# A change to a kernel

A Trainium2 kernel in raw Bass. Each change is traced through the code before it is run; then its result is given, and at the end why.

## The inputs

From the reference program:

~~~python
kernel_name = 'mk_gnn_resnorm_d2_gnn_r8_3ee653'
~~~

The reference program's inputs, by name, type and shape:

~~~text
x: float32 [6250, 64]
src: int32 [200000]
dst: int32 [200000]
edge_type_32: int32 [200000]
edge_weight: float32 [200000]
L0_gnn_weight: float32 [4, 64, 64]
L0_gnn_w_comp: float32 [32, 4]
L0_gnn_bias: float32 [64]
L1_gnn_W: float32 [64, 64]
L1_gnn_b: float32 [64]
~~~

## The kernel

This version passes the check below. Parts that the changes do not touch are left out, as marked.

~~~python
import concourse.bass as bass
from concourse import mybir
from contextlib import ExitStack
N = 6250
E = 200000
D = 64
R = 32
B = 4
P = 128
CH = 8
U = 3
WIN = 44
# ... lines 13 to 19 left out
TURNS = -(-BLOCKS // TURN)
STEPS = (ITERS + 1) * U
TILES = -(-N // P)
WB = 107
NPAD = TILES * P + max(WIN, WB)
BATCH_TILES = (7, 7, 7, 7, 7, 6, 4, 4)
BATCHES = len(BATCH_TILES)
BATCH = max(BATCH_TILES)
FIRST_TILE = [sum(BATCH_TILES[:b]) for b in range(BATCHES + 1)]
HALF = B // 2
EXTRA = -(-N // WIN)
DENSE = U * CH
QUAD = 4
QUADS = CH // QUAD
QUARTERS = U * QUADS
DENSE_CHUNKS = ITERS * DENSE
SPREAD = 7
LANE = P // QUAD
LEAST = 91
BLK = TILES * WB
KEYS = TILES * SPREAD
REACH = SPREAD - 1
OWN = SPREAD - 2
OVER = 4
DENSE_OF = [range(s * CH, s * CH + CH) for s in range(U)]
PAIRS = DENSE // 2
NODES_OF = [OWN] * (DENSE - 1) + [SPREAD]
LAST_BANK = (DENSE - 1) % 4
ROUND = 12582912.0
TURNED_AT = (11, 20, 29, 39, 48, 56, 61)
FIRST_APPLIED = TURNED_AT[0]
FIRST_REGULAR = 5
FIRST_STEPS = FIRST_REGULAR * U
TWO_HOTS = (5, 8, 12)
FIRST_KEYS_AT = (2, 4, 10)
LATER_KEYS_AT = (12, 21, 30, 40, 49)
KEY_PIECES = [(0, 1), (1, 4), (5, 10)] + [(15 + 10 * m, 10) for m in range(5)]
# ... lines 57 to 63 stand in the diff
FREED_BY = [min(b for b in range(BATCHES) if FIRST_TILE[b + 1] * P >= (v + 1) * SLOT) for v in range(EARLY_SLOTS)]
BANKS = 4
FETCHES = 4
MIXED_UNTIL = FIRST_REGULAR
FETCH_UNTIL = TURNED_AT[1] + 2
FETCHED = [i for i in range(FETCHES, FETCH_UNTIL) if i % FETCHES == FETCHES - 1]
FETCHED_ROWS = (24, 40, 32, 32)
REGISTERS = 16
NEAR = 4
KEPT = 8
GATHERED_BEHIND = {2: 5, 4: 8, 6: 9}
KEPT_FROM = ITERS * U - 5
def batches_done(b):
    return sum(at <= b for at in TURNED_AT)
def tiles_done(b):
    return FIRST_TILE[batches_done(b)]
def first_hots():
    found, unit = {}, 0
    for step in range(2, FIRST_STEPS):
        found[step] = list(range(unit, unit + (2 if step in TWO_HOTS else 1)))
        unit = found[step][-1] + 1
    assert unit == FIRST_STEPS + 1
    return found
def apart(blocks):
    return [blocks[n] for m in range(0, len(blocks), 4) for n in (m + 1, m + 3, m, m + 2) if n < len(blocks)]
LATE = (3, 6, 12, 15, 18, 27)
NORMS_OF_Y = ((0, 1), (2, 3), (4, 5), (6,), (7,))
def plan_visits():
    steps, waiting = {}, []
    for i in range(ITERS):
        last = max([e for e in QUOTA if TURNED_AT[e] + 2 <= i], default=0)
        if last and i == TURNED_AT[last] + 2:
            seen = 0 if last == 1 else OPEN[last - 1]
            of_entered = [(b, k, k + 1, k == batches_done(b) > 0) for b in apart(range(seen, OPEN[last])) for k in range(batches_done(b), last + 1)]
            of_seen = [(b, last, last + 1, False) for b in apart(range(seen))]
            waiting = of_entered + waiting + of_seen if last >= AHEAD_FROM else waiting + of_seen + of_entered
        for s in range(U):
            n = QUOTA[last][s] if last else 0
# ... lines 102 to 105 left out
    for b in apart(range(TURNED_AT[-1])) + apart(range(TURNED_AT[-1], ITERS)):
# ... lines 107 to 114 left out
    at = {unit[0]: unit for unit in high}
    return steps, late, low + of_two + [at[b] for b in (OPEN[-2] + 1, OPEN[-2], *apart(range(OPEN[-2] + 2, TURNED_AT[-1])), *apart(range(TURNED_AT[-1], ITERS)))]
VISITS, LEFT_OVER, REST = plan_visits()
UNITS = [unit for step in range(ITERS * U) for unit in VISITS[step]] + LEFT_OVER + REST
BEGUN = [sum(len(VISITS[m]) for m in range(n)) for n in range(ITERS * U + 1)]
REST_AT = len(UNITS) - len(REST)
LATE_AT = BEGUN[-1]
UNIT_WORDS = [(FIRST_TILE[end] - FIRST_TILE[k] + bool(with_partial)) * WB for _, k, end, with_partial in UNITS]
# ... lines 123 to 135 left out
COMPLETES = [max(n for n, (b, _, _, _) in enumerate(REST) if b < at) for at in TURNED_AT]
# ... lines 137 to 149 left out
assert len(TURNED_AT) == BATCHES - 1 and sum(n for _, n in KEY_PIECES) == ITERS
assert (B * SPREAD) <= LANE and TAIL <= QUAD and N - 1 + WB <= NPAD
LAST = N - (TILES - 1) * P
def gnn_two_layers(nc, x, src, dst, etype, eweight, w0, w_comp, bias0, w1, bias1, out):
# ... lines 154 to 163 left out
    partial_table = nc.dram_tensor("partial_table", (ITERS * P, WB), f32, kind="Internal").ap()
# ... lines 165 to 168 left out
    with ctx:
# ... lines 170 to 282 left out
        partials = sb("partials", [P, 2, WB])
# ... lines 284 to 292 left out
        def tile_of(u, t):
            return slots[slot_of[u]][:, t * WB:(t + 1) * WB]
# ... lines 295 to 303 left out
        def partial_of(u):
            return slots[slot_of[u]][:, UNIT_WORDS[u] - WB:UNIT_WORDS[u]]
        slot_of, used_last, loads_of, loads_until, free_at = [], [], [0] * len(slots), [], {}
        for u, (b, k, end, with_partial) in enumerate(UNITS):
            if u < BEGUN[-1]:
                step = next(n for n in range(ITERS * U) if BEGUN[n + 1] > u)
                opened = max(e for e in QUOTA if TURNED_AT[e] + 2 <= step // U)
                v = u % sum(freed_by <= opened for freed_by in FREED_BY)
            else:
                v = (EARLY_SLOTS + u - BEGUN[-1]) % SLOTS
            assert UNIT_WORDS[u] <= (SLOT if v < EARLY_SLOTS else LATE_SLOT)
            slot_of.append(v)
            used_last.append(free_at.get(v))
            free_at[v] = u
            loads_of[v] += 32 if with_partial else 16
            loads_until.append(loads_of[v])
        step_of_unit = [step for step in range(ITERS * U) for _ in VISITS[step]]
        loads_at, loads_begun = {step: [] for step in range(ITERS * U)}, 0
        for u in range(BEGUN[-1]):
            freed = (TURNED_AT[FREED_BY[slot_of[u]]] + 1) * U + 1 if used_last[u] is None else step_of_unit[used_last[u]]
            loads_begun = max(loads_begun, freed + 1, step_of_unit[u] - 2, UNITS[u][0] * U + 3 * U)
            assert loads_begun <= step_of_unit[u]
            loads_at[loads_begun].append(u)
        TOGETHER = BATCH * max(len(of) for of in NORMS_OF_Y)
        stats = sb("stats", [P, TOGETHER, 6])
        mean = sb("mean", [P, TOGETHER])
        half_diff = sb("half_diff", [P, TOGETHER])
        var_eps = sb("var_eps", [P, TOGETHER])
        std = sb("std", [P, TOGETHER])
        rstd = sb("rstd", [P, TOGETHER])
        neg_mean_rstd = sb("neg_mean_rstd", [P, TOGETHER])
        inv_deg = sb("inv_deg", [P, TILES])
        deg_scratch = sb("deg_scratch", [P, TILES])
        types_ps = pb("types_ps", [P, 512])
        coefs_ps = pb("coefs_ps", [P, 512])
        turn_ps = [types_ps, coefs_ps]
        partial_ps = coefs_ps[:, 64:64 + WB]
        dve_ps = pb("dve_ps", [P, 512])
        type_of_row = dve_ps[:, 0:1]
        win_iota = dve_ps[:, R:R + WIN]
        key_words = dve_ps[:, R + WIN:R + WIN + KEYS]
        key_iota = key_words.bitcast(f16).rearrange("p (v t) -> p v t", t=2)
        coef_w = dve_ps[:, 420:420 + CH * B].rearrange("p (c b) -> p c b", b=B)
        w_now_words = dve_ps[:, 460:460 + 3 * DENSE // 2].bitcast(i32)
        w_now = dve_ps[:, 460:460 + 3 * DENSE // 2].bitcast(bf16).rearrange("p (w j) -> p w j", w=3)
        key_now = dve_ps[:, 496:496 + QUADS]
# ... lines 350 to 359 stand in the diff
        y_ps = [window_ps, parts_ps]
        x_loaded = sem("x_loaded")
        params_loaded = sem("params_loaded")
        dst_loaded = sem("dst_loaded")
        consts_ready = sem("consts_ready")
        pool_step = sem("pool_step")
        params_zeroed = sem("params_zeroed")
        diag_ready = sem("diag_ready")
        bases_spread = sem("bases_spread")
        passes_ready = sem("passes_ready")
        start_step = sem("start_step")
        bases_read = sem("bases_read")
        base_ready = sem("base_ready")
        base_again = sem("base_again")
        rows_loaded = {a: sem(f"rows_loaded{a}") for a in (SRC, DST, WEIGHT)}
        rows_are_float = {a: sem(f"rows_are_float{a}") for a in (SRC, DST)}
        types_loaded = [sem(f"types_loaded{r}") for r in range(2)]
        type_step = sem("type_step")
        wc_step = sem("wc_step")
        wc_ready = sem("wc_ready")
        sources_ready = sem("sources_ready")
        first_rows_loaded = sem("first_rows_loaded")
        weights_ready = sem("weights_ready")
        acc_zeroed = sem("acc_zeroed")
        rows_turned = sem("rows_turned")
        edges_ready = sem("edges_ready")
        idx_ready = sem("idx_ready")
        gathers_begun = sem("gathers_begun")
        gathers_paced = sem("gathers_paced")
        counts_reset = sem("counts_reset")
        passes_begun = sem("passes_begun")
        rows_gathered = [sem(f"rows_gathered{s}") for s in range(U)]
        rows_listed = sem("rows_listed")
        bytes_listed = sem("bytes_listed")
        rows_fetched = [sem(f"rows_fetched{r}") for r in range(2)]
        types_hot = sem("types_hot")
        coefs_ready = sem("coefs_ready")
# ... lines 397 to 400 left out
        window_added = sem("window_added")
# ... lines 402 to 457 left out
        unit_read = sem("unit_read")
        unit_added = sem("unit_added")
# ... lines 460 to 475 left out
        FREE = 2 * U + 1
# ... lines 477 to 483 left out
        ALL_SUMMED = STEPS + FREE
# ... lines 485 to 487 left out
        START_BANKS = [dense_ps[0][:, :], node_ps[:, :], parts_ps[:, :], window_ps[:, 400:512]]
        def slot_is_free(step):
            return step + FREE - (U - 1)
# ... lines 491 to 496 left out
        def turned_before(h):
            return sum(at < h for at in TURNED_AT)
# ... lines 499 to 524 left out
        def load_unit(queue, u):
            b, k, end, with_partial = UNITS[u]
            v = slot_of[u]
            if used_last[u] is not None:
                queue.wait_ge(unit_read, used_last[u] + 1)
            elif v < EARLY_SLOTS:
                queue.wait_ge(x1_normed, FREED_BY[v] + 1)
            elif v < EARLY_SLOTS + n_room_slots:
                held = ITERS - 2
                queue.wait_ge(block_applied, held + 1)
                queue.wait_ge(blocks_stored[held % 2], 16 * (held // 2 + 1) + 16)
            else:
                queue.wait_ge(dense_summed, ALL_HOTS)
            queue.wait_ge(blocks_stored[b % 2], 16 * (b // 2 + 1) + 16)
            queue.dma_start(slots[v][:, 0:(FIRST_TILE[end] - FIRST_TILE[k]) * WB],
                         block_table[b * P:(b + 1) * P, FIRST_TILE[k] * WB:FIRST_TILE[end] * WB]).then_inc(unit_loaded[v], 16)
            if with_partial:
                queue.wait_ge(partials_stored[b % 2], 16 * (b // 2 + 1))
                queue.dma_start(partial_of(u), partial_table[b * P:(b + 1) * P, :]).then_inc(unit_loaded[v], 16)
        @block.sync
        def _(sp):
# ... lines 546 to 577 left out
            def fetch_rows(i):
# ... lines 579 to 582 left out
                if v == 0 and n:
                    sp.wait_ge(rows_read, FETCHED[n - 1] * U + U + FREE)
                first = sum(FETCHED_ROWS[:v])
                for r in range(first, first + FETCHED_ROWS[v], REGISTERS):
                    end = min(r + REGISTERS, first + FETCHED_ROWS[v])
                    _, found = nc.values_load_multi_w_load_instructions(
                        listed_rows[n:n + 1, r:end], engines=[mybir.EngineType.SP], min_val=0, max_val=(N - 1) * D * 4,
                        skip_runtime_bounds_check_because="sources are rows of x, as the reference takes them")
                    for p, at in zip(range(r, end), found):
                        sp.dma_start(fetched_rows[p:p + 1, :].bitcast(u8), x_bytes[:, bass.ds(at, D * 4)]).then_inc(rows_fetched[n % 2], 16)
            x_bytes = x.rearrange("(a n) f -> a (n f)", a=1).bitcast(u8)
            whole_types = etype[0:ITERS * U * CH * P].rearrange("(i q c e) -> i q c e", q=QUARTERS, c=4, e=P)
            last_types = etype[ITERS * U * CH * P:CHUNKS * P].rearrange("(c e) -> c e", e=P)
            def load_types(k, i, r):
                sp.wait_ge(types_hot, (k * (ITERS + 1) + i) * U + 1)
                for c in range(4):
                    rows = whole_types[bass.ds(i, 1), :, c, :].rearrange("i q e -> (i q) e").unsqueeze(0).to_broadcast([R, QUARTERS, P])
                    sp.dma_start(type_rows[R * c:R * c + R, r, :, :], rows).then_inc(types_loaded[r], 16)
            def load_last_types(k, r):
                sp.wait_ge(types_hot, (k * (ITERS + 1) + ITERS) * U + 1)
                for c in range(TAIL):
                    sp.dma_start(type_rows[R * c:R * c + R, r, 0, :], last_types[c:c + 1, :].to_broadcast([R, P])).then_inc(types_loaded[r], 16)
                sp.sem_inc(types_loaded[r], TYPE_LOADS - 16 * TAIL)
            def store_block(b, h):
                done = tiles_done(h)
                sp.wait_ge(chunk_copied, b * DENSE + DENSE + FREE_BANKS)
                sp.dma_start(block_table[bass.ds(b * P, P), done * WB:BLK],
                             blocks_out[:, h % 2, done:TILES, :].rearrange("p h w -> p (h w)")).then_inc(blocks_stored[h % 2], 16)
            def store_partial(b, h):
                sp.wait_ge(partial_taken, b + 1)
                sp.dma_start(partial_table[bass.ds(b * P, P), :], partials[:, h % 2, :]).then_inc(partials_stored[h % 2], 16)
            with sp.If(early == 1):
                list_rows()
                for i in range(2):
                    load_types(0, i, i)
                sp.wait_ge(bytes_listed, 1)
                for i in range(FIRST_REGULAR):
                    load_types(0, i + 2, i % 2)
# ... lines 621 to 626 stand in the diff
                        load_last_types(0, i % 2)
                    fetch_rows(i)
                    if tiles_done(i - 1):
                        store_partial(i - 1, i - 1)
                    if i == ITERS - 1:
                        for u in range(LATE_AT, LATE_AT + n_room_slots):
                            load_unit(sp, u)
                    store_block(i, i)
                for u in range(LATE_AT + n_room_slots, LATE_AT + SLOTS):
                    load_unit(sp, u)
                store_partial(ITERS - 1, ITERS - 1)
                for u in range(LATE_AT + SLOTS, len(UNITS)):
                    load_unit(sp, u)
            with sp.If(early == 0):
                with sp.Fori(0, passes) as k:
                    for i in range(2):
                        load_types(k, i, i)
                    with sp.Fori(0, ITERS // 2 - 1) as m:
                        for r in range(2):
                            load_types(k, m * 2 + (r + 2), r)
                    load_types(k, ITERS - 1, 0)
                    load_last_types(k, 1)
                sp.sem_inc(room_free, 1)
            sp.wait_ge(y_normed, BATCHES)
            sp.dma_start(out[FIRST_TILE[-2] * P:(TILES - 1) * P, :].rearrange("(t p) f -> p t f", p=P),
                         h_nodes[:, FIRST_TILE[-2]:TILES - 1, :]).then_inc(y_stored, 16)
            for p0, p1 in even(LAST):
                sp.dma_start(out[(TILES - 1) * P + p0:(TILES - 1) * P + p1, :], h_nodes[p0:p1, TILES - 1, :]).then_inc(y_stored, 16)
            sp.wait_ge(y_stored, 16 * (BATCHES + 2))
        @block.gpsimd
        def _(pool):
            nc.gpsimd.memset(ones[:, 0:P], 1.0).then_inc(pool_step, 1)
            nc.gpsimd.memset(ident[:, :], 0.0).then_inc(pool_step, 1)
            pool.wait_ge(pool_step, 2)
            nc.gpsimd.affine_select(out=ident[:, :], in_=ident[:, :], compare_op=ALU.not_equal, fill=1.0, base=0,
                                    pattern=[[-1, P]], channel_multiplier=1).then_inc(consts_ready, 1)
# ... lines 663 to 710 left out
            def reset_counts(kk):
                pool.wait_ge(group_summed, kk * STEPS + FREE)
# ... lines 713 to 762 left out
        def _(act):
# ... lines 764 to 805 left out
            for n, (bank, (i0, i1)) in enumerate(zip(START_BANKS, START_ITERS)):
                act.wait_ge(starts_spread, n + 1 if n < len(START_ITERS) - 1 else n + 2)
                nc.scalar.copy(starts[:, i0:i1, :], bank[:, 0:(i1 - i0) * DENSE].rearrange("p (i j) -> p i j", j=DENSE))
            nc.scalar.copy(tail_starts[:, :], window_ps[:, 508:508 + TAIL]).then_inc(starts_copied, 1)
# ... lines 810 to 818 left out
            def copy_part(step, q, count):
                act.wait_ge(rows_read, step + 1 + FREE)
                act.wait_ge(group_summed, step - 1 + FREE)
# ... lines 822 to 837 left out
            def copy_self(b, part, bank):
# ... lines 839 to 841 left out
                nc.scalar.copy(acc1[0:D, (FIRST_TILE[b] + t0) * P:(FIRST_TILE[b] + t1) * P],
                               bank[0:D, 0:(t1 - t0) * P]).then_inc(self_added, 1)
# ... lines 844 to 853 left out
            def begin_block(b, u, h):
# ... lines 855 to 858 left out
                nc.scalar.copy(blocks_out[:, h % 2, :, LEAST:WB], zero[:, 0:1].unsqueeze(2).to_broadcast([P, TILES, WB - LEAST])).then_inc(tail_zeroed, 1)
            def offsets_of(b, s):
                _, found = nc.values_load_multi_w_load_instructions(
                    offsets[0:1, b, DENSE_OF[s].start:DENSE_OF[s].stop], engines=[mybir.EngineType.Activation], min_val=0, max_val=WB - SPREAD,
                    skip_runtime_bounds_check_because="take_starts limits every offset to 0 to WB - SPREAD")
# ... lines 864 to 868 left out
                act.wait_ge(dense_summed, n + 1 + FREE_HOTS)
                act.wait_ge(chunk_copied, n + FREE_BANKS)
                nodes = max(NODES_OF[j], REACH)
                nc.scalar.copy(blocks_out[:, h % 2, :, bass.ds(offset, nodes)],
                               dense_ps[j % 4][:, 0:nodes * TILES].rearrange("p (w h) -> p h w", h=TILES)).then_inc(chunk_copied, 1)
            def copy_unit(b, h, s):
                for j, offset in zip(DENSE_OF[s], offsets_of(b, s)):
                    copy_chunk(b, h, j, offset)
            with act.If(early == 1):
                def index(step):
                    if step < ITERS * U:
                        index_group(rows_read, step, step, step % U, CH, 1)
                    else:
                        index_group(rows_read, step, step, 0, TAIL, U)
                for step in range(2, FIRST_STEPS):
                    copy_part(step - 2, step % 2, 1)
                    index(step + 1)
                    if step >= U:
                        for unit in first_hots()[step - 1]:
                            b, s = divmod(unit, U)
                            if s == 0:
                                begin_block(b, b // 2, b)
                            copy_unit(b, b, s)
                for i in range(FIRST_REGULAR, ITERS):
                    turned = TURNED_AT.index(i - 1) if i - 1 in TURNED_AT else None
                    for s in range(U):
                        if s == 0:
                            begin_block(i, i // 2, i)
                        if turned is not None and s == 1:
                            act.wait_ge(norm_ready, turned + 1)
                        if turned is not None and s == 2:
                            clear_upper(turned)
                        for j, offset in zip(DENSE_OF[s], offsets_of(i, s)):
                            copy_chunk(i, i, j, offset)
                            v = j - DENSE_OF[s].start
                            if turned is not None and s == 2 and v == 0:
                                copy_self(turned, 0, parts_ps)
# ... lines 906 to 913 stand in the diff
                                    last.then_inc(x1_normed, 1)
                        if turned is not None and s == 1:
                            store_x1(turned)
                        if turned is not None and s == 2:
                            copy_self(turned, 1, parts_ps)
                    if i in TURNED_AT:
                        take_root(0, TURNED_AT.index(i))
                copy_part(ITERS * U - 2, 1, 1)
                copy_part(ITERS * U - 1, 0, 1)
                copy_part(ITERS * U, 1, U)
                take_root(0, BATCHES - 1)
                store_x1(BATCHES - 1)
                clear_upper(BATCHES - 1)
                for part, bank in enumerate((parts_ps, window_ps)):
                    copy_self(BATCHES - 1, part, bank)
                for n, of in enumerate(NORMS_OF_Y[:-1]):
                    take_root(1, n)
                    for b in of:
                        normalise_all(1, b)
                        store_y(b)
                take_root(1, len(NORMS_OF_Y) - 1)
            with act.If(early == 0):
                with act.Fori(0, passes) as k:
                    with act.Fori(0, ITERS) as i:
                        with act.If(k * ITERS + i > 0):
                            for s in range(U):
                                index_group(group_summed, k * STEPS + i * U + s, i * U + s, s, CH, 1)
                    index_group(group_summed, k * STEPS + ITERS * U, ITERS * U, 0, TAIL, U)
                for b in range(BATCHES):
                    take_root(0, b)
                    if b < BATCHES - 1:
                        normalise_all(0, b)
                    store_x1(b)
                    clear_upper(b)
                    for part in range(2):
                        copy_self(b, part, sums_ps[1 + part])
                with act.Fori(0, passes) as k:
# ... lines 951 to 962 left out
        def _(pe):
            pe.sem_inc(group_summed, FREE)
            pe.sem_inc(rows_read, FREE)
# ... lines 966 to 998 left out
            for h in range(2):
                n = P if h == 0 else GROUPS - 1 - P
                at = P * h
                for k in range(QUADS):
                    firsts = first_lanes[0:n, h, QUAD * k:QUAD * k + QUAD, :].rearrange("p c l -> p (c l)")
                    nc.tensor.matmul(window_ps[:, k * GROUPS + at:k * GROUPS + at + n], firsts, ident[0:n, 0:n], start=True, stop=True)
            n, at = GROUPS - P, GROUPS - 1
            nc.tensor.matmul(window_ps[0:TAIL * LANE, at:at + 1], first_lanes[0:n, 1, CH - TAIL:CH, :].rearrange("p c l -> p (c l)"),
# ... lines 1007 to 1014 left out
            for n, (bank, (i0, i1)) in enumerate(zip(START_BANKS, START_ITERS)):
# ... lines 1016 to 1019 left out
                nc.tensor.matmul(bank[:, 0:(i1 - i0) * DENSE], ident[:, 0:1].to_broadcast([P, P]),
                                 dests[:, i0 * DENSE:i1 * DENSE], start=True, stop=True).then_inc(starts_spread, 1)
            nc.tensor.matmul(window_ps[:, 508:508 + TAIL], ident[:, 0:1].to_broadcast([P, P]),
# ... lines 1023 to 1030 left out
            def look_up_coefs(step, s, chunks, count, halves=None):
                pe.wait_ge(types_hot, step + 1 + FREE_TYPES)
                pe.wait_ge(coefs_weighted, step + 1)
                for h in halves or range(-(-chunks // 4)):
                    n = min(4, chunks - 4 * h)
                    for w in range(3):
                        last = nc.tensor.matmul(coefs_ps[:, 4 * h * B:(4 * h + n) * B], type_hot[0:n * R, s, h, :],
# ... lines 1038 to 1074 left out
            def place_parts(step, q, chunks, count, part=None):
# ... lines 1076 to 1078 left out
                pe.wait_ge(window_added, step + FREE)
                for k in part or range(quads):
                    for h in range(2):
                        last = nc.tensor.matmul(window_ps[D * h:D * h + D, 0:HALF * WIN], parts[:, q, k, :],
# ... lines 1083 to 1100 left out
            def sum_group(layer, step, s, q, use, chunks, count):
                pe.wait_ge(rows_gathered[s], use)
                pe.wait_ge(factors_ready, step + 2)
                pe.wait_ge(window_added, slot_is_free(step))
# ... lines 1105 to 1127 left out
            def transform(layer, b, bank):
                for t in range(BATCH_TILES[b]):
                    cols = slice((FIRST_TILE[b] + t) * P, (FIRST_TILE[b] + t + 1) * P)
                    if layer == 0:
                        to = bank[:, t * D:(t + 1) * D]
                        for c in range(HALF):
                            last = nc.tensor.matmul(to, acc0[:, c, cols], w0_sb[:, c, :], start=(c == 0), stop=(c == HALF - 1))
                    else:
                        last = nc.tensor.matmul(bank[:, t * (D + 1):(t + 1) * (D + 1)], acc1[0:D + 1, cols], w1_deg[:, :], start=True, stop=True)
                last.then_inc(nodes_out, 1)
            def turn_x1(b, part, bank, first):
                t0, t1 = halves_of(b)[part]
                pe.wait_ge(x1_normed, b + 1)
                for t in range(t0, t1):
                    last = nc.tensor.transpose(bank[0:D, (t - t0) * P:(t - t0 + 1) * P], x_nodes[:, FIRST_TILE[b] + t, first:first + D], ident[:, :])
                last.then_inc(x1_turned, 1)
            def sum_unit_of_block(u, to):
                b, k, end, with_partial = UNITS[u]
                v = slot_of[u]
                pe.wait_ge(unit_loaded[v], loads_until[u])
                if with_partial:
                    nc.tensor.matmul(to, ident[:, :], partial_of(u), start=True, stop=False, skip_group_check=True)
                tiles = FIRST_TILE[end] - FIRST_TILE[k]
                for t in range(tiles):
                    side = t % 2 * D
                    last = nc.tensor.matmul(to[side:side + D, :], x_nodes[:, FIRST_TILE[k] + t, 1:D + 1], tile_of(u, t),
                                            start=(not with_partial and t < 2), stop=(t >= tiles - 2), skip_group_check=True)
                last.then_inc(unit_read, 1)
            def visit_late(u):
# ... lines 1157 to 1160 left out
                if g >= BANKS:
                    pe.wait_ge(unit_added, sum(LATE_RUNS[g - BANKS]))
# ... lines 1163 to 1165 left out
                for m in range(n):
                    pe.wait_ge(unit_loaded[slot_of[u + m]], loads_until[u + m])
                    if UNITS[u + m][3]:
                        nc.tensor.matmul(to[:, m, 0:WB], ident[:, :], partial_of(u + m), start=not begun, stop=False, skip_group_check=True)
                        begun = True
                tiles = FIRST_TILE[end] - FIRST_TILE[k]
                for t in range(tiles):
                    side = t % 2 * D
                    last = nc.tensor.matmul(to[side:side + D, :, 0:WB], x_nodes[:, FIRST_TILE[k] + t, 1:D + 1], of_blocks[:, :, t * WB:(t + 1) * WB],
                                            start=(not begun and t < 2), stop=(t >= tiles - 2), skip_group_check=True)
                last.then_inc(unit_read, n)
            def use_coefs(step):
                pe.wait_ge(coefs_weighted, step + 1)
                if BEGUN[step]:
                    pe.wait_ge(unit_added, BEGUN[step])
            def transform_near(b):
                bank = y_ps[b % 2]
# ... lines 1183 to 1185 left out
                if b < BATCHES - 1:
                    pe.wait_ge(unit_added, REST_AT + 1 + COMPLETES[b])
                else:
                    pe.wait_ge(unit_added, len(UNITS))
# ... lines 1190 to 1192 left out
                for t in range(BATCH_TILES[b]):
                    cols = slice((FIRST_TILE[b] + t) * P, (FIRST_TILE[b] + t + 1) * P)
                    last = nc.tensor.matmul(bank[:, t * (D + 1):(t + 1) * (D + 1)], acc1[:, cols], w1_twice[:, :], start=True, stop=True)
                last.then_inc(nodes_out, 1)
            with pe.If(early == 1):
# ... lines 1198 to 1216 left out
                        place(*of_last, step % 2, [v - 5])
                pe.wait_ge(counts_reset, 1)
                pe.wait_ge(starts_copied, 1)
                pe.wait_ge(overs_read, 1)
                pe.wait_ge(no_node_zeroed, 1)
                look_up(0, 0)
                look_up(0, 1)
                for step in range(2, FIRST_STEPS):
                    i, s = divmod(step, U)
                    b, t = divmod(step - 2, U)
                    sum_rows(b, t, step % 2)
                    if step > 2:
                        for unit in first_hots()[step - 1]:
                            sum_unit(unit // U, unit // U, unit % U)
                    place(b, t, step % 2)
                    look_up(i, s)
                for i in range(FIRST_REGULAR, ITERS):
                    turns = TURNED_AT.index(i) if i in TURNED_AT else None
                    turned = TURNED_AT.index(i - 1) if i - 1 in TURNED_AT else None
                    taken = turned_before(i - 1)
                    for s in range(U):
                        step = i * U + s
                        j0, of_last = DENSE_OF[s].start, divmod(step - 2, U)
                        mixed = i < MIXED_UNTIL
                        for j in range(j0, j0 + (1 if mixed else 2)):
                            sum_chunk(i, i, j)
                        if taken and s == 0:
                            pe.wait_ge(self_added, 2 * taken)
                        if turns is not None and s == 1:
                            pe.wait_ge(nodes_read, turns + 1)
                        if turned is not None and s == 2:
                            pe.wait_ge(self_added, 2 * turned + 1)
                        if mixed:
                            for v in range(CH - 1):
                                between(i, s, v)
                                sum_chunk(i, i, j0 + v + 1)
                        else:
                            sum_rows(*of_last, step % 2)
                            for j in range(j0 + 2, j0 + 5):
                                sum_chunk(i, i, j)
                            place(*of_last, step % 2)
                            for j in range(j0 + 5, j0 + CH):
                                sum_chunk(i, i, j)
                        use_coefs(step)
                        if s == 2 and tiles_done(i - 1):
                            pe.wait_ge(partial_taken, i)
                        if s == 1 and tiles_done(i - 1):
                            apply_block(i - 1, i - 1)
                        for u in range(BEGUN[step], BEGUN[step + 1]):
                            sum_unit_of_block(u, visit_ps[u - BEGUN[step]])
                        if mixed:
                            look_up_coefs(step, s, CH, 1, [1])
                        else:
                            look_up(i, s)
                        if turns is not None and s == 0:
                            pe.wait_ge(window_added, (i - 1) * U + 1 + FREE)
                            transform(0, turns, parts_ps)
                        if turned is not None and s > 0:
                            turn_x1(turned, s - 1, parts_ps, 1)
                use_coefs(ITERS * U)
                apply_block(ITERS - 1, ITERS - 1)
                look_up_coefs(ITERS * U, 0, TAIL, U)
                sum_rows(ITERS - 1, 1, 1)
                place(ITERS - 1, 1, 1)
                late = [LATE_AT] + [LATE_AT + n for n in LATE]
                for u in range(late[0], late[1]):
                    visit_late(u)
                sum_rows(ITERS - 1, 2, 0)
                for u in range(late[1], late[2]):
                    visit_late(u)
                place(ITERS - 1, 2, 0)
                for u in range(late[2], late[3]):
                    visit_late(u)
                sum_parts(ITERS * U, 0, 1, ITERS * WHOLE + 16 * TAIL, TAIL, U)
                for u in range(late[3], late[4]):
                    visit_late(u)
                place_parts(ITERS * U, 1, TAIL, U)
                for u in range(late[4], late[5]):
                    visit_late(u)
                pe.wait_ge(window_added, ALL_SUMMED)
                transform(0, BATCHES - 1, window_ps)
                for u in range(late[5], late[6]):
                    visit_late(u)
                turn_x1(BATCHES - 1, 0, parts_ps, 1)
                turn_x1(BATCHES - 1, 1, window_ps, 1)
                pe.wait_ge(partial_taken, ITERS)
                pe.wait_ge(coefs_weighted, ITERS * U + 1 + U)
                for u in range(REST_AT, len(UNITS)):
                    visit_late(u)
                    if u - REST_AT == OVER_AT:
                        sum_over()
                    if u - REST_AT == TAIL_AT:
                        sum_tail()
                    if u - REST_AT in TRANSFORM_AFTER:
                        transform_near(TRANSFORM_AFTER.index(u - REST_AT))
                transform_near(BATCHES - 1)
            with pe.If(early == 0):
# ... lines 1314 to 1323 left out
                pe.wait_ge(window_added, passes * STEPS + FREE)
# ... lines 1325 to 1341 left out
                pe.wait_ge(window_added, passes * 2 * STEPS + FREE)
# ... lines 1343 to 1347 left out
        def _(dve):
# ... lines 1349 to 1357 left out
            dve.sem_inc(window_added, FREE)
# ... lines 1359 to 1471 left out
            nc.vector.scalar_tensor_tensor(window_keys[:, :, 0:whole], window_ps[:, 0:QUADS * GROUPS].rearrange("p (k g) -> p k g", g=GROUPS)[:, :, 0:whole],
                                           node_of_row[:, 0:1], first_base[:, 0:whole].unsqueeze(1).to_broadcast([P, QUADS, whole]), ALU.add, ALU.subtract)
            nc.vector.scalar_tensor_tensor(window_keys[0:TAIL * LANE, 0, whole:GROUPS], window_ps[0:TAIL * LANE, whole:GROUPS],
                                           node_of_row[0:TAIL * LANE, 0:1], first_base[0:TAIL * LANE, whole:GROUPS], ALU.add,
                                           ALU.subtract).then_inc(window_keys_ready, 1)
            for b, at in enumerate(TURNED_AT):
# ... lines 1478 to 1480 left out
            for b in range(BATCHES - 1):
                nc.vector.tensor_scalar(reached[:, b:b + 1], least_behind[:, b:b + 1], float(FIRST_TILE[b + 1] * P), None, ALU.is_lt)
                at = (OPEN[b] - 1) * U
                last = nc.vector.tensor_scalar(reached[:, BATCHES - 1 + b:BATCHES + b], first_base[0:1, at:at + 1],
                                               float(FIRST_TILE[b + 1] * P - WB), None, ALU.is_gt)
# ... lines 1486 to 1499 left out
            nc.vector.tensor_scalar(bounds[:, 2:3], bounds[:, 0:1], float(WB - SPREAD), None, ALU.is_gt)
# ... lines 1501 to 1539 left out
            def take_starts():
# ... lines 1541 to 1544 left out
                nc.vector.tensor_scalar(offsets[:, :, :], start_room, 0.0, float(WB - SPREAD), ALU.max, ALU.min).then_inc(offsets_ready, 1)
# ... lines 1546 to 1609 left out
            def weigh_parts(step, g, q, chunks, count):
# ... lines 1611 to 1618 left out
                nc.vector.tensor_tensor(coef_w[:, 0:chunks, :],
                                        coefs_ps[:, 0:chunks * B].rearrange("p (c b) -> p c b", b=B),
                                        weights[:, cols].unsqueeze(2).to_broadcast([P, chunks, B]),
                                        ALU.mult).then_inc(coefs_weighted, count)
                dve.wait_ge(rows_read, step - 1 + FREE)
# ... lines 1624 to 1630 left out
                dve.wait_ge(group_summed, step - 1 + FREE)
# ... lines 1632 to 1637 left out
            def weigh(layer, step, g, q, chunks, count):
# ... lines 1639 to 1643 left out
                dve.wait_ge(group_summed, step + FREE)
                if layer == 0:
                    dve.wait_ge(coefs_ready, step + 1)
                    nc.vector.tensor_tensor(coef_w[:, 0:chunks, :],
                                            coefs_ps[:, 0:chunks * B].rearrange("p (c b) -> p c b", b=B),
# ... lines 1649 to 1661 left out
            def add_window(layer, step, g, s, count):
                node = dve.value_load(base_int[0:1, bass.ds(g, 1)], min_val=0, max_val=N)
                dve.wait_ge(group_summed, step + 1 + FREE)
                dve.wait_ge(window_added, step + FREE)
# ... lines 1666 to 1672 left out
                last.then_inc(window_added, count)
# ... lines 1674 to 1738 left out
            def take_x1(b, bank):
# ... lines 1740 to 1743 left out
                nc.vector.tensor_tensor(above, bank[:, 0:n * D].rearrange("p (t f) -> p t f", t=n),
# ... lines 1745 to 1757 left out
            def take_y(b, bank):
# ... lines 1759 to 1761 left out
                rows = bank[:, 0:n * (D + 1)].rearrange("p (t f) -> p t f", t=n)
# ... lines 1763 to 1777 left out
            with dve.If(early == 1):
# ... lines 1779 to 1823 left out
                def add_unit(u, of, node):
                    dve.wait_ge(unit_read, u + 1)
                    settled = u - 1 if u and abs(UNITS[u][0] - UNITS[u - 1][0]) > 1 else u
                    if settled > 0:
                        dve.wait_ge(unit_added, settled)
                    nc.vector.tensor_tensor(acc1[:, bass.ds(node, WB)], acc1[:, bass.ds(node, WB)], of, ALU.add).then_inc(unit_added, 1)
                def list_over():
                    dve.wait_ge(over_step, 6)
                    _, chunks = nc.values_load_multi_w_load_instructions(
                        over_chunk[0:1, 0:OVER], engines=[mybir.EngineType.DVE], min_val=0, max_val=DENSE_CHUNKS - 1,
                        skip_runtime_bounds_check_because="a chunk's number is one of 1 to DENSE_CHUNKS, or 0 where none is listed")
                    all_starts = starts[:, :, :].rearrange("p i j -> p (i j)")
                    for m, c in enumerate(chunks):
                        at = bass.ds(c, 1)
                        nc.vector.tensor_scalar(over_weights[:, m:m + 1], dests[:, at], float(OWN), over_ok[:, m:m + 1],
                                                ALU.is_equal, ALU.mult).then_inc(over_step, 1)
                        nc.vector.tensor_copy(over_idx[:, m:m + 1], sources[:, at])
                        nc.vector.tensor_scalar(over_node[:, m:m + 1], all_starts[0:1, at], float(OWN), None, ALU.add)
                        dve.wait_ge(over_step, 7 + m)
                        last = nc.vector.tensor_tensor(over_weights[:, m:m + 1], over_weights[:, m:m + 1], weights[:, at], ALU.mult)
                    last.then_inc(over_weighed, 1)
                def add_over(u):
                    _, nodes = nc.values_load_multi_w_load_instructions(
                        over_node[0:1, 0:OVER], engines=[mybir.EngineType.DVE], min_val=0, max_val=N + SPREAD,
                        skip_runtime_bounds_check_because="a node of a listed chunk is one of N, and the first chunk's first stands where none is listed")
                    dve.wait_ge(self_added, 2 * BATCHES)
                    dve.wait_ge(upper_cleared, BATCHES)
                    dve.wait_ge(over_summed, 1)
                    dve.wait_ge(unit_added, u)
                    for m, node in enumerate(nodes):
                        if m:
                            dve.wait_ge(over_added, m)
                        nc.vector.tensor_tensor(acc1[0:D, bass.ds(node, 1)], acc1[0:D, bass.ds(node, 1)], over_sums[:, m:m + 1],
                                                ALU.add).then_inc(over_added, 1)
                def add_tail(u):
                    node = dve.value_load(base_int[0:1, ITERS * U:ITERS * U + 1], min_val=0, max_val=N)
                    dve.wait_ge(tail_summed, 1)
                    dve.wait_ge(over_added, OVER)
                    dve.wait_ge(unit_added, u)
                    nc.vector.tensor_tensor(acc1[0:D, bass.ds(node, WIN)], acc1[0:D, bass.ds(node, WIN)], tail_sums,
                                            ALU.add).then_inc(tail_added, 1)
                def take_of(step):
                    if step % U == 1 and tiles_done(step // U - 1):
                        take_partial(step // U - 1, step // U - 1)
                    for u in range(BEGUN[step], BEGUN[step + 1]):
                        add_unit(u, visit_ps[u - BEGUN[step]], node_of(UNITS[u][0]))
                def add_late(u):
                    g = RUN_OF[u]
                    add_unit(u, runs_ps[g % BANKS][:, u - LATE_RUNS[g][0], 0:WB], node_of(UNITS[u][0]))
                for i in range(FIRST_REGULAR, ITERS):
                    turns = TURNED_AT.index(i) if i in TURNED_AT else None
                    turned = TURNED_AT.index(i - 1) if i - 1 in TURNED_AT else None
                    taken = turned_before(i - 1)
                    for s in range(U):
                        step = i * U + s
                        if s == 1 and turns is not None:
                            take_x1(turns, parts_ps)
                        types(i, i // 2, i, s)
                        back(*divmod(step - U, U))
                        front(*divmod(step - 1, U), (step - 1) % 2)
                        if taken and s == 1:
                            dve.wait_ge(self_added, 2 * taken)
                            dve.wait_ge(upper_cleared, taken)
                        take_of(step - 1)
                        if s == 0 and turned is not None:
                            end_norm(0, turned)
                        if s < U - 1:
                            make_hots(i, s + 1)
                        elif i < ITERS - 1:
                            make_hots(i + 1, 0)
                        if s == 0 and turns is not None:
                            add_bias(turns)
                        if s == 0 and i == ITERS - 1:
                            add_bias(BATCHES - 1)
                        if step >= KEPT_FROM:
                            keep_nodes((step - KEPT_FROM) * KEPT, (step - KEPT_FROM) * KEPT + KEPT)
                        if s == 1 and turns is not None:
                            begin_norm(0, turns)
                        if i == FIRST_REGULAR + 1 and s == 0:
                            list_over()
                        if s == 1 and i in LATER_KEYS_AT:
                            make_keys(len(FIRST_KEYS_AT) + LATER_KEYS_AT.index(i))
                compare_types(0, ITERS // 2, 1, 0, TAIL, U)
                back(ITERS - 1, 0)
                front(ITERS - 1, U - 1, 0)
# ... lines 1909 to 1925 left out
                take_x1(BATCHES - 1, window_ps)
# ... lines 1927 to 2027 left out
~~~

## The check

Each version is built for the chip and then run in the instruction-level simulator with its race detector on. The run must end, and the outputs must be finite and agree with the reference within bounds. A version can fail by a data race, a semaphore race, a deadlock, NaN or inf, wrong values, a read of memory that it has not written, or a refusal by the build. The simulator fills memory that was never written with NaN and refuses most reads of bytes that still belong to an earlier tile.

## Change 1, to the kernel above

~~~diff
--- before.py
+++ after.py
@@ -57,7 +57,8 @@
 MOST_KEYS = 10
 CHECKED_AT = TURNED_AT[-1]
 OPEN = (8, 18, 27, 36, 46, 54, 59)
-QUOTA = {1: (1, 1, 1), 2: (1, 1, 1), 3: (2, 1, 2), 4: (3, 2, 2), 5: (3, 3, 3), 6: (3, 3, 3)}
+QUOTA = {1: (1, 1, 1), 2: (1, 1, 1), 3: (2, 1, 2), 4: (3, 2, 2), 5: (3, 3, 3), 6: (6, 6, 6)}
+MANY_FROM = TURNED_AT[6] + 2
 AHEAD_FROM = 5
 SLOT = BATCH * P
 EARLY_SLOTS = (TILES - BATCH_TILES[-1]) * P // SLOT
@@ -350,10 +351,10 @@
         chunk_iota = dve_ps[:, R:R + SPREAD]
         sums_ps = [pb(f"sums_ps{s}", [P, 512]) for s in range(U)]
         node_ps = pb("node_ps", [P, 512])
-        visit_ps = [coefs_ps[:, at:at + WB] for at in (176, 284, 392)]
         dense_ps = [pb("dense_ps", [P, 512]), node_ps, types_ps, sums_ps[2]]
         runs_ps = [bank[:, 0:JOINED * 108].rearrange("p (n w) -> p n w", w=108) for bank in dense_ps]
         window_ps, parts_ps = sums_ps[0], sums_ps[1]
+        visit_ps = [bank[:, at:at + WB] for bank, at in ((coefs_ps, 176), (coefs_ps, 284), (coefs_ps, 392), (window_ps, 96), (window_ps, 204), (window_ps, 312))]
         over_ps = sums_ps[2]
         over_sums = coefs_ps[0:D, 0:OVER]
         tail_sums = partial_ps[0:D, 0:WIN]
@@ -621,6 +622,9 @@
                     fetch_rows(i)
                     store_block(i, i)
                 for i in range(FIRST_REGULAR, ITERS):
+                    if i >= MANY_FROM:
+                        for u in (u for s in range(U) for u in loads_at[i * U + s]):
+                            load_unit(sp, u)
                     if i < ITERS - 2:
                         load_types(0, i + 2, i % 2)
                     elif i == ITERS - 2:
@@ -906,8 +910,9 @@
                             if v == (3 if i < MIXED_UNTIL else 0):
                                 copy_part(i * U + (s - 2), (i + s) % 2, 1)
                                 index(i * U + s + 1)
-                                for u in loads_at[i * U + s]:
-                                    load_unit(act, u)
+                                if i < MANY_FROM:
+                                    for u in loads_at[i * U + s]:
+                                        load_unit(act, u)
                             if turned is not None and s == 1 and v < BATCH_TILES[turned]:
                                 last = normalise(x_nodes, turned, v)
                                 if v == BATCH_TILES[turned] - 1:
~~~

### Trace

1. The diff, in order.
 - Hunk 1: `QUOTA[6]` goes from `(3, 3, 3)` to `(6, 6, 6)`; `MANY_FROM = TURNED_AT[6] + 2` is 63. It feeds `plan_visits`, `UNITS`, `BEGUN`, `slot_of`, `loads_at` and `LATE_AT`.
 - Hunk 2: `visit_ps` grows to six regions: three in `coefs_ps` (176, 284, 392) and three in `window_ps` (96, 204, 312).
 - Hunk 3: SP issues the `load_unit` calls for `i >= 63`, at the head of the trip.
 - Hunk 4: ACT keeps those calls only for `i < 63`.

2. Sizes. E/128 gives 1563 chunks, and `U * CH` is 24, so ITERS is 65 and TAIL is 3. Only trips 63 and 64 (steps 189 to 194) use the new quota. Counting quotas from i = 22 gives 27 + 30 + 45 + 56 + 45 = 203 units before step 189, so `BEGUN[189]` = 203, `BEGUN[190]` = 209 and `BEGUN[195]` = 239.

3. Is a visit region out of range or overlapping? Regions in `window_ps` cover 96:203, 204:311 and 312:419. `place_parts` writes `window_ps[..., 0:HALF * WIN]`, which is 0:88. The bytes are disjoint, and 419 is below 512. The name `window_ps` is bound on the line above the new list. Byte overlap closes.

4. Do start flags damage a sum? The Trainium skill's PSUM page says a first matmul clears the bits of the whole bank on the quadrants written, not the data. `MIXED_UNTIL` equals `FIRST_REGULAR`, so the mixed branch never runs, and `place(*of_last, step % 2)` is issued whole before the visits. Each visit is also finished before the next begins. No open group is interrupted, and the data of the window survives. This closes.

5. Slots. EARLY_SLOTS is 45 * 128 // 896 = 6. With every slot freed, `u % 6` gives six distinct slots for units 203 to 208. A unit at step 190 reuses a slot last read at step 189, so `freed + 1` is 190 and `assert loads_begun <= step_of_unit[u]` holds. Before each reload, `queue.wait_ge(unit_read, used_last[u] + 1)` stands, whichever queue issues it. Loads of one slot from ACT and SP therefore cannot be in flight together, and `unit_loaded[v]` keeps its counts.

6. Can SP block the machine? At i = 63 it waits for reads up to step 190 before `load_last_types`, `store_partial(62, 62)` and `store_block(63, 63)`. Types of trip 64 were requested at i = 62. A unit is planned at least 3U steps after its block, so loads at step 191 need block 60 at most, stored by SP in an earlier trip. Block 61, whose buffer trip 63 reuses, is also stored before. At i = 64 reads up to step 193 are awaited; blocks 62 and 63 and partial 62 have been issued for storage. No cycle appears in the printed waits.

7. Left-over plan. Eighteen more units leave `waiting`, and `LATE` still ends at 27. PE visits `LATE_AT` to `LATE_AT + 27`, then starts at `REST_AT`. Whether these still meet depends on lines 102 to 114, which are left out, as are further assertions. No finding rests on this.

8. The PSUM page says that TensorE writes and VectorE reads of one bank and quadrant at one time collide even on disjoint columns. What protects the old regions? `use_coefs(step)` waits `coefs_weighted` to `step + 1` and `unit_added` to `BEGUN[step]`. When PE next writes `coefs_ps`, DVE has finished its coefficient reads and earlier unit reads there. At s == 2 the `partial_taken` wait adds the partial. The bank `coefs_ps` is covered as a whole.

9. Is `window_ps` covered likewise? Take step 189, PE side: `place` of step 187, `use_coefs(189)`, then units 203 to 208, of which 206 to 208 write `window_ps`. DVE side, trip of step 190: `types`, then `back` of step 187, then `front` of step 189, then `take_of(189)`. `back` consumes the window placed for step 187. Its body is left out, but `add_window` waits `group_summed` and increments `window_added`, the counter that `place_parts` awaits before rewriting this bank. PE's visits of step 189 only waited for the DVE trip of step 189 (`front` of 188, `unit_added` 203). Nothing printed makes them follow `back(187)`, nor makes `back(187)` follow them.

10. The opposite direction at PE step 190. `place` of step 188 carries `pe.wait_ge(window_added, step + FREE)`, which asks for step 187's window to have been added. DVE gives that in `back(187)`, before `take_of(189)`. After that increment PE may write `window_ps[:, 0:88]`, while DVE continues with `front(189)` and then `add_unit` for 206 to 208, reading `window_ps[:, 96:419]`. `use_coefs(190)` waits `unit_added` 209 but is issued after this `place`. So the wait stands too late for the bank.

11. Could another chain order them? The `rows_read` and `group_summed` waits in `copy_part` and `weigh_parts` concern the parts path. `types_hot` and `dense_summed` do not count `unit_added`. DVE's `make_hots` for following chunks comes after `take_of(189)`, but the hots for step 190 were made in its trip of step 189, ahead of all this; PE can reach `place(188)` with them. The overlap remains possible, recurring through steps 191 to 194. All 128 partitions are touched by both sides, so quadrants do not separate them.

12. Weighing. Slots, bytes, flags and the SP queue close on printed lines. The late plan is undecided by them. The shared bank `window_ps` has lost its single-owner handoff: TensorE writes the next window while VectorE reads units 206 to 208, and visits can meet the window read. The forecast is a PSUM bank conflict, met at about steps 189 and 190; a hang or refusal from the unseen late plan is the lesser possibility.

Verdict before the run: it fails with a data race (chance of passing: 17 in 100).

### Result

The version failed with a data race.

~~~text
PsumBankConflict: PSUM bank conflict (core 0): PE WRITE(sums_ps0) and the earlier DVE READ(sums_ps0) both use PSUM bank 3, partitions 0-31, and nothing orders them: the earlier instruction is DVE instruction #3236 and engine PE is only synchronized with DVE instructions through #3228.
Prior Instruction I-55743 : DVE TensorTensor out=[dt.float32@acc_room_set:R[DVE_tmp_55746][[12758, 128], [6379, 2], [1, 44]]] in=[dt.float32@acc_room_set:R[DVE_tmp_55746][[12758, 128], [6379, 2], [1, 44]], dt.float32@sums_ps0_set:[[512, 128], [1, 88]]] op=AluOpType.add  update:S[window_added]++1
Current Instruction I-43495 :  PE Matmult wait:S[unit_loaded1]>=1040 out=[dt.float32@sums_ps0_set+96:[[512, 128], [1, 107]]] in=[dt.float32@acc_room_set+7917:[[12758, 128], [1, 107]], dt.float32@ident_set:[[128, 128], [1, 128]]] start_tensor_calc=True stop_tensor_calc=False tile_size=(128, 128) tile_position=(0, 0) 
~~~

## Trying a fix

Step 9 found this. `sums_ps0` is `window_ps`; the PE write at +96, 107 wide, is the fourth visit region, and the DVE TensorTensor reading `[1, 88]` and raising `window_added` is the window add. Steps 9 and 10 name both missing orders; a repair needs one wait for each.

~~~diff
--- before.py
+++ after.py
@@ -1260,4 +1260,6 @@
                             for j in range(j0 + 2, j0 + 5):
                                 sum_chunk(i, i, j)
+                            if i >= MANY_FROM:
+                                pe.wait_ge(unit_added, BEGUN[step])
                             place(*of_last, step % 2)
                             for j in range(j0 + 5, j0 + CH):
@@ -1269,4 +1271,6 @@
                             apply_block(i - 1, i - 1)
                         for u in range(BEGUN[step], BEGUN[step + 1]):
+                            if u - BEGUN[step] == 3:
+                                pe.wait_ge(window_added, step - 1 + FREE)
                             sum_unit_of_block(u, visit_ps[u - BEGUN[step]])
                         if mixed:
~~~

Before its fourth visit PE waits for the window placed in that step; before the next placement it waits for the previous step's units. DVE's `back` stands ahead of the `front` that needs PE's coming look-up, and `take_of(step - 1)` needs only earlier PE work, so no cycle shows. After step 194, `use_coefs(ITERS * U)` guards the bank. Waits inside left-out helpers, or a late-plan fault so far hidden, remain the risk; a pass is likely. Chance of passing: 80 in 100.

The patched version passed the check.

The run confirms that the two waits together satisfy the check; neither was tested alone, and the patched version was not run on a chip. The patch cures the fault and keeps the quota of six visits per step and the loads on SP. It gives up overlap: PE holds `look_up` until DVE has added the window. The `window_added` wait could stand before the visit loop, but would also hold the visits in `coefs_ps`.

## Why change 1 failed

The Trainium skill's PSUM page sets the unit of ownership at bank and quadrant, so disjoint columns do not separate a TensorE write from a VectorE read. In the passing kernel every visit through `visit_ps` lay in `coefs_ps`, which `use_coefs` hands back to PE, and the window's bank was rewritten behind `window_added`. A chip would be harmed if the accesses coincide: it raises an error, and the colliding read can return wrong data.

The trace in hindsight. The forecast was right, and step 9 decided it. Step 10's second direction was never run by itself; the patched version closes it with the `unit_added` wait before `place`.

Step 2's "`BEGUN[189]` = 203, `BEGUN[190]` = 209 and `BEGUN[195]` = 239" rests on left-out lines 102 to 105. With six per step, the fourth visits are 206, 212 and so on, all `u % 6` = 2, whereas the message waits on `unit_loaded1` for offset 96. If that name means slot 1, those counts cannot all hold; the right ones are not printed. The unit numbers in steps 5, 9, 10 and 12 and the "Eighteen more units" of step 7 share this doubt, but the ordering argument does not need them.

Step 7's doubt is settled for the check: the patched version keeps the same plan and passes.

To carry over. When new matmul outputs are placed in free columns of a PSUM bank already in use, check both directions against every other engine's access to that bank in the same quadrants. Here these are the old reads before the new writes, and the new reads before the next old write. A wait placed after the old write does not cover that write.
